# A change to a kernel

A Trainium2 kernel in Tile. Each change is traced through the code before it is run; then its result is given, and at the end why.

## The inputs

From the reference program:

~~~python
kernel_name = 'mk_sandwich_d1_jaxref_r4_2899e7'
_drawn_inputs = setup_inputs
def setup_inputs(seed: int=0):
    np.random.seed(seed)
    _w = jnp.asarray
    def _L0_attn_setup():
        import jax, jax.numpy as jnp
        import numpy as np
        B, S, DIM, HD = (64, 200, 256, 128)
        BASE = 10000.0
        def _rope(t, cos, sin):
            tr = t[..., 0::2]
            ti = t[..., 1::2]
            rr = tr * cos - ti * sin
            ri = tr * sin + ti * cos
            return jnp.stack([rr, ri], axis=-1).reshape(t.shape)
        key = jax.random.key(seed)
        ks = jax.random.split(key, 5)
        x = jax.random.normal(ks[0], (B, S, DIM), jnp.float32)
        si = DIM ** (-0.5)
        so = HD ** (-0.5)
        wq = jax.random.normal(ks[1], (HD, DIM), jnp.float32) * si
        wk = jax.random.normal(ks[2], (HD, DIM), jnp.float32) * si
        wv = jax.random.normal(ks[3], (HD, DIM), jnp.float32) * si
        wo = jax.random.normal(ks[4], (DIM, HD), jnp.float32) * so
        return {'x': x, 'wq': wq, 'wk': wk, 'wv': wv, 'wo': wo}
    _L0_attn_in = _L0_attn_setup()
    def _L0_ffn_setup():
        import jax, jax.numpy as jnp
        import numpy as np
        EPS = 1e-09
        RMS_EPS = 1e-06
        TOP_K = 2
        LOOPS = 2
        def _rmsnorm(x, w):
            var = jnp.mean(x * x, axis=-1, keepdims=True)
            return x * jax.lax.rsqrt(var + RMS_EPS) * w
        def _swiglu(x, w1, w3, w2):
            h = jax.nn.silu(x @ w1) * (x @ w3)
            return h @ w2
        key = jax.random.key(seed)
        ks = jax.random.split(key, 5)
        B, S, D, F, E = (4, 512, 256, 512, 8)
        z = jax.random.normal(ks[0], (B, S, D), dtype=jnp.float32)
        norm_w = jnp.ones((D,), dtype=jnp.float32)
        router_w = jax.random.normal(ks[1], (D, E), dtype=jnp.float32) * 0.02
        w1 = jax.random.normal(ks[2], (E, D, F), dtype=jnp.float32) * 0.02
        w3 = jax.random.normal(ks[3], (E, D, F), dtype=jnp.float32) * 0.02
        w2 = jax.random.normal(ks[4], (E, F, D), dtype=jnp.float32) * 0.02
        return {'z': z, 'norm_w': norm_w, 'router_w': router_w, 'w1': w1, 'w3': w3, 'w2': w2}
    _L0_ffn_in = _L0_ffn_setup()
    _d = {'L0_attn_x': _L0_attn_in['x'], 'L0_attn_wq': _L0_attn_in['wq'], 'L0_attn_wk': _L0_attn_in['wk'], 'L0_attn_wv': _L0_attn_in['wv'], 'L0_attn_wo': _L0_attn_in['wo'], 'L0_ffn_norm_w': _L0_ffn_in['norm_w'], 'L0_ffn_router_w': _L0_ffn_in['router_w'], 'L0_ffn_w1': _L0_ffn_in['w1'], 'L0_ffn_w3': _L0_ffn_in['w3'], 'L0_ffn_w2': _L0_ffn_in['w2']}
    _x0 = _d['L0_attn_x']
    _d['L0_attn_x'] = jax.random.normal(jax.random.fold_in(jax.random.key(seed), 1), (2, 2048, 256), dtype=_x0.dtype)
    del _x0
    return _d
def setup_inputs(seed=0):
    import zlib
    import numpy as np
    out = dict(_drawn_inputs(seed))
    spreads = {'L0_ffn_norm_w': (1.0, 0.6)}
    factors = {'L0_ffn_router_w': 4.253, 'L0_ffn_w1': 3.705, 'L0_ffn_w3': 3.655, 'L0_ffn_w2': 3.656}
    for name, (base, spread) in spreads.items():
        noise = np.random.default_rng([zlib.crc32(name.encode()), seed]).standard_normal(out[name].shape)
        drawn = base * np.exp(spread * noise) if base else spread * noise
        out[name] = jnp.asarray(drawn.astype(out[name].dtype))
    for name, factor in factors.items():
        out[name] = (out[name] * factor).astype(out[name].dtype)
    return out
~~~

## The kernel

This version passes the check below. Parts that the changes do not touch are left out, as marked.

~~~python
import itertools
import math
from contextlib import ExitStack
import concourse.bass as bass
import concourse.tile as tile
from concourse import mybir
from concourse._compat import with_exitstack
from concourse.masks import make_identity
F32 = mybir.dt.float32
I32 = mybir.dt.int32
BF16 = mybir.dt.bfloat16
AF = mybir.ActivationFunctionType
ALU = mybir.AluOpType
AX = mybir.AxisListType
PSUM = bass.MemoryType.PSUM
DRAM = bass.MemoryType.DRAM
P = 128
G = 4
# ... lines 19 to 21 left out
LOOPS = 2
TOP_K = 2
# ... lines 24 to 40 left out
):
    nc = tc.nc
    ctx.enter_context(tc.manual_schedule())
    B, S, D = x.shape
    HD = wq.shape[0]
    E, _, F = w1.shape
    ND = D // P
    NF = F // P
    TB = G * P
    NT = S // P
# ... lines 51 to 53 left out
    T = B * NT
    NX = TOP_K * T + E - 1
    SPLIT = NT + 2
    GROUPS = ((0, SPLIT), (SPLIT, T))
    NM = max(t1 - t0 for t0, t1 in GROUPS)
    FULL = TOP_K * SPLIT
    WHOLE = FULL - (E - 1)
    Z = D + E
    WE = 2 * ND * F + NF * Z
    R = D + 1
    xb = x.rearrange("b s d -> (b s) d").rearrange("(n t p) d -> n p t d", t=G, p=P)
# ... lines 65 to 68 left out
    const = ctx.enter_context(tc.tile_pool(name="const", bufs=1, **left))
    wpool = ctx.enter_context(tc.tile_pool(name="experts", bufs=1, **left))
    small = ctx.enter_context(tc.tile_pool(name="small", bufs=4, **left))
    dram = ctx.enter_context(tc.tile_pool(name="scratch", bufs=1, space=DRAM))
    bigs = [ctx.enter_context(ExitStack()) for _ in range(B)]
    x1d = [
        dram.tile([P, 2, D], F32, name=f"x1d{i}", tag=f"x1d{i}") for i in range(T // 2)
    ]
    given = [
        dram.tile([(NX + 2 * T) * P, Z if l < LOOPS - 1 else D], F32, name=f"given{l}", tag=f"given{l}")
        for l in range(LOOPS)
# ... lines 80 to 86 stand in the diff
    nc.gpsimd.memset(neg_half, -0.5)
# ... lines 88 to 96 stand in the diff
    column = const.tile([P, P], F32, name="column")
    low = const.tile([P, 1], F32, name="low")
    high = const.tile([P, TOP_K, T], F32, name="high")
    def constants():
        nc.gpsimd.affine_select(
            out=before,
            in_=ones[:, :P],
            pattern=[[1, P]],
# ... lines 105 to 107 left out
            channel_multiplier=-1,
        )
# ... lines 110 to 119 stand in the diff
            k = [n for _, n in what["pattern"]]
            if len(k) == 3:
# ... lines 122 to 127 left out
        numbers(spare, pattern=[[P, NX]], base=0, channel_multiplier=1)
        numbers(first_row, pattern=[[P, NX]], base=0, channel_multiplier=0)
        numbers(column, pattern=[[1, P]], base=0, channel_multiplier=0)
        numbers(low, pattern=[[1, 1]], base=1, channel_multiplier=1)
        numbers(
            high.rearrange("p k t -> p (k t)"),
            pattern=[[2, TOP_K], [4, T // 2], [1, 2]],
            base=0,
            channel_multiplier=0,
        )
    csum = const.tile([P, E], F32, name="csum")
    woT = const.tile([P, D + E], F32, name="woT")
    mvs = const.tile([P, 3, T, 2], F32, name="mvs")
# ... lines 141 to 153 left out
    def ln_stats(src, n, kept=None):
        st = small.tile([P, G, 6], F32, tag="ln_st", name="ln_st")
        if kept is None:
            mv = small.tile([P, G, 2], F32, tag="ln_mv", name="ln_mv")
            rstd = small.tile([P, G], F32, tag="ln_rstd", name="ln_rstd")
        else:
            k, t0 = kept
            mv = mvs[:, k, t0 : t0 + n, :]
            rstd = rds[:, k, t0 : t0 + n]
        for t in range(n):
            nc.vector.bn_stats(st[:, t, :], src[:, t, :])
            nc.vector.bn_aggr(mv[:, t, :], st[:, t, :])
        rsqrt(rstd[:, :n], mv[:, :n, 1], LN_EPS)
        return mv, rstd
# ... lines 168 to 195 left out
    def load_blocks(dst, rows, i, n, engines=(nc.sync,) * 4):
        w = D // 4
        return [
            engines[b].dma_start(
                out=dst[32 * b : 32 * (b + 1), :].rearrange("t (a d) -> t a d", d=w),
                in_=rows[i * P : (i + n) * P, b * w : (b + 1) * w].rearrange(
                    "(a t) d -> t a d", t=32
                ),
            )
            for b in range(4)
        ]
    def turn_blocks(dst, src):
        n = dst.shape[1]
        nc.vector.transpose(
# ... lines 210 to 216 stand in the diff
            self.loop, self.g, self.other = loop, g, other
            self.t0, t1 = GROUPS[g]
            self.n = t1 - self.t0
            self.ts = slice(self.t0, t1)
# ... lines 221 to 227 stand in the diff
            if 2 * i < self.n:
                nc.sync.dma_start(
# ... lines 230 to 232 left out
                self.loaded += 1
# ... lines 234 to 251 stand in the diff
            return gains[:, loop, k, t : t + 1]
        def add_first(self, loop, i, y):
# ... lines 254 to 266 stand in the diff
            def col(a):
                return a.rearrange("p (t o) -> p t o", o=1).to_broadcast(full)
            def one(tag):
                return rpool.tile([P, NM], F32, tag=tag, name=tag)[:, :n]
# ... lines 271 to 301 left out
        def logits(self):
            n = self.n
            last = self.loop - 1
# ... lines 305 to 309 left out
            y = {i: self.load_given(last, i, nc.sync) for i in range(2)}
            yield SLOT
            ms = rpool.tile([P, NM], F32, tag="fl_sd", name="ms")[:, :n]
# ... lines 313 to 325 stand in the diff
                        lg[:, part, :],
                        self.z[:, part, D:Z],
                        rms[:, part].rearrange("p (t o) -> p t o", o=1).to_broadcast([P, w, E]),
# ... lines 329 to 338 stand in the diff
                        ms[:, part], rms[:, part], 1.0 / D, RMS_EPS, ALU.mult, ALU.add
                    )
                    nc.gpsimd.tensor_tensor(rms[:, part], ms[:, part], neg_half[:, :w], ALU.pow)
# ... lines 342 to 347 left out
                if 0 <= i - 1 < n // 2:
# ... lines 349 to 358 stand in the diff
            full = [P, E, self.n]
            m = rpool.tile([P, 1, NM], F32, tag=f"{tag}_m", name=f"{tag}_m")[:, :, : self.n]
            km = rpool.tile([P, 1, NM], F32, tag="km", name="km")[:, :, : self.n]
            oh = self.tile_(f"{tag}_oh")
# ... lines 363 to 369 stand in the diff
            return m, oh
        def route(self, pool, tag):
            n = self.n
            full = [P, E, n]
# ... lines 374 to 395 left out
            for k, m in enumerate((m1, m2)):
# ... lines 397 to 407 stand in the diff
                cumf, ones[:, : E * n], pc[:, 1, :], 0.0, ALU.mult, ALU.add
# ... lines 409 to 414 left out
            def small_(tag):
                return rpool.tile([P, E, 1], F32, tag=tag, name=tag)
            first, num = small_("first"), small_("num")
            nc.vector.memset(first[:, 0:1, 0], 0.0)
            nc.vector.tensor_copy(first[:, 1:, 0], cum[:, : E - 1, n - 1])
            nc.vector.tensor_tensor(num[:, :, 0], cum[:, :, n - 1], first[:, :, 0], ALU.subtract)
            yield 3
# ... lines 422 to 439 stand in the diff
            )
# ... lines 441 to 489 left out
            nc.vector.tensor_tensor(self.at, self.at, self.within, ALU.subtract)
            self.end = end
# ... lines 492 to 505 stand in the diff
            nc.vector.tensor_reduce(count, past, AX.X, ALU.add)
            yield
            if self.g == 0:
                self.count = which = count
# ... lines 510 to 516 stand in the diff
                nc.vector.tensor_mul(count, count, ge)
# ... lines 518 to 521 left out
                of = self.other.count[:, WHOLE:]
# ... lines 523 to 526 left out
            clip = row("clip")
            nc.vector.tensor_scalar_min(clip, which, float(E - 1))
# ... lines 529 to 564 stand in the diff
                            a[:, :, t : t + c]
# ... lines 566 to 575 left out
                    one, two = (numbers[:, :, :c, v, :] for v in range(2))
                    nc.vector.tensor_tensor(one, spread_(self.at, w), same(tiles), ALU.is_equal)
                    nc.vector.tensor_tensor(
# ... lines 579 to 587 stand in the diff
                acc = self.acc[:, :, :WHOLE]
            else:
                acc = self.acc
# ... lines 591 to 593 left out
            def row(tag, kind=F32):
                return rpool.tile([P, NX - WHOLE], kind, tag=tag, name=tag)[:, :m]
            number, more, some = row("number"), row("more"), row("some")
            nc.vector.scalar_tensor_tensor(
# ... lines 598 to 633 stand in the diff
                nc.scalar.activation(
                    to[:, t, :],
                    z[:, t, :],
                    AF.Identity,
                    bias=nb[:, t : t + 1],
# ... lines 639 to 708 stand in the diff
                    rhs=self.z[:, 2 * i : 2 * i + 2, :D],
# ... lines 710 to 757 stand in the diff
            self.loop, self.i = loop, i
            self.turn = turns[loop][0 if i < WHOLE else 1]
            self.first = self.second = None
        def row(self, table):
            i = self.i - self.turn.lo
            return table[:, i : i + 1]
        def gather(self):
            k = self.i % 2
            if k == 0:
                self.xg = spool.tile([P, 2, R], F32, tag="xg", name="xg", bufs=2)
            else:
                self.xg = self.before.xg
            i = nc.gpsimd.indirect_dma_start(
# ... lines 771 to 773 left out
                in_offset=bass.IndirectOffsetOnAxis(ap=self.row(self.turn.token), axis=0),
            )
# ... lines 776 to 790 stand in the diff
        def turned(self):
            self.xT = fp.tile([P, ND, P], F32, tag="xT", name="xT", bufs=3)
            turn_blocks(self.xT, self.xb)
        def hidden(self):
# ... lines 795 to 797 left out
            p1 = ps_h.tile([P, F], F32, tag="p1", name="p1")
            p3 = ps_h.tile([P, F], F32, tag="p3", name="p3")
# ... lines 800 to 809 left out
            self.a = fp.tile([P, F], F32, tag="a", name="a")
# ... lines 811 to 817 stand in the diff
            else:
# ... lines 819 to 825 stand in the diff
                    out=gb[32 * b : 32 * (b + 1)].rearrange("t k (a d) -> t (k a) d", d=w),
                    in_=self.gd[:, b * w : (b + 1) * w].rearrange("(a t) d -> t a d", t=32),
# ... lines 828 to 834 stand in the diff
            w = Z if self.loop < LOOPS - 1 else D
            for f in range(NF):
                o = 2 * A + f * Z
                nc.tensor.matmul(
# ... lines 839 to 842 left out
                    stop=(f == NF - 1),
                )
# ... lines 845 to 851 stand in the diff
                out_offset=bass.IndirectOffsetOnAxis(ap=self.row(self.turn.to), axis=0),
# ... lines 853 to 860 left out
    jobs = [Job(l, i) for l in range(LOOPS) for i in range(NX)]
    NJ = len(jobs)
# ... lines 863 to 865 left out
        jobs[m].before = jobs[m - 1]
# ... lines 867 to 869 left out
    def fetch_rows(m, rest=()):
# ... lines 871 to 892 left out
        if kept <= min(m + AHEAD + 1, NJ - 1):
            keep()
# ... lines 895 to 904 stand in the diff
    loaded = 0
    hold = [
        bigs[b].enter_context(tc.tile_pool(name=f"seq{b}", bufs=1, **(left if b else right)))
# ... lines 908 to 911 left out
    with tc.tile_pool(name="proj1", bufs=1, **left) as p1, tc.tile_pool(
        name="proj", bufs=2, **left
    ) as pp, tc.tile_pool(name="proj_t", bufs=3, space=PSUM) as ps_t, tc.tile_pool(
# ... lines 915 to 922 left out
        xs = []
# ... lines 924 to 945 left out
        held = {}
# ... lines 947 to 972 left out
                tp = ps_t.tile([P, G, P], F32, tag="tp", name="tp_h")
# ... lines 974 to 1017 left out
                tp = ps_t.tile([P, G, P], F32, tag="tp", name="tp_qk")
# ... lines 1019 to 1027 left out
            tp = ps_t.tile([P, 3, P], F32, tag="tp", name="tp_w")
# ... lines 1029 to 1049 left out
                tp = ps_t.tile([P, ND, P], F32, tag="tp", name="tp_wo")
# ... lines 1051 to 1053 left out
                tp = ps_t.tile([P, 2, E], F32, tag="tp", name="tp_wr")
# ... lines 1055 to 1069 left out
    QG = 2
# ... lines 1071 to 1074 left out
    with tc.tile_pool(name="prob", bufs=9, **left) as pprob, tc.tile_pool(
        name="probT", bufs=4, **left
    ) as ppt, tc.tile_pool(name="att", bufs=2, **left) as pa, tc.tile_pool(
        name="att_s", bufs=NKC + 1, space=PSUM
    ) as ps_s, tc.tile_pool(name="att_t", bufs=2, space=PSUM) as ps_t, tc.tile_pool(
        name="att_o", bufs=1, space=PSUM
    ) as ps_o:
        sc, nms, s4s, prs, pts, pos, ys = {}, {}, {}, {}, {}, {}, {}
        pw = bigs[0].enter_context(tc.tile_pool(name="turned", bufs=1, **right))
# ... lines 1084 to 1094 left out
            ps = ps_t.tile([P, NF, E], F32, tag="tp", name="tp_e")
# ... lines 1096 to 1143 left out
            tp = ps_t.tile([P, 2, QG, P], F32, tag="tp", name="tp_p")
# ... lines 1145 to 1167 left out
        def leave(p):
# ... lines 1169 to 1177 left out
            for i in range(QG):
                nc.vector.tensor_reduce(rs[:, i : i + 1], s4s.pop(QG * p + i), AX.X, ALU.add)
            nc.vector.reciprocal(rs, rs)
# ... lines 1181 to 1187 stand in the diff
            nc.sync.dma_start(out=xr, in_=x2[p])
            for i in range(QG):
                py = (
                    ps_r.tile([P, Z], F32, tag="r", name="py_l")
# ... lines 1192 to 1227 left out
            yield
            nc.sync.dma_start(out=zrows(0, p), in_=y[:, :, :R])
# ... lines 1230 to 1236 stand in the diff
            if 0 <= u - NKC < NS * NP:
                exponents(u - NKC)
            p, a = divmod(u - LEAD, NS)
            if 0 <= p < NP:
                transposes(p, a)
            for gen in list(leaving):
# ... lines 1243 to 1257 stand in the diff
            if a == 0 and 0 < p <= NP:
                values(p - 1, NS - 1)
                leaving.append(leave(p - 1))
                next(leaving[-1])
                if p == NP // B:
                    bigs[0].close()
                    rpool = ctx.enter_context(tc.tile_pool(name="route", bufs=1, **right))
                    spool = ctx.enter_context(tc.tile_pool(name="rows", bufs=2, **right))
# ... lines 1266 to 1278 left out
            elif a == 5 and 0 <= p - 1 < E:
                next(scaling)
# ... lines 1281 to 1330 stand in the diff
def _rope_tables(seq, hd):
# ... lines 1332 to 1358 left out
    _, seq, _ = inputs["L0_attn_x"].shape
# ... lines 1360 to 1371 left out
~~~

## The check

Each version is built for the chip and then run in the instruction-level simulator with its race detector on. The run must end, and the outputs must be finite and agree with the reference within bounds. A version can fail by a data race, a semaphore race, a deadlock, NaN or inf, wrong values, a read of memory that it has not written, or a refusal by the build. The simulator fills memory that was never written with NaN and refuses most reads of bytes that still belong to an earlier tile. Tile gives a tile its slot at its first write; tiles of one tag take their slots in the order in which the code first writes them, while other ready work may be reordered; a deadlock over slots is found when the kernel is built.

## Change 1, to the kernel above

~~~diff
--- before.py
+++ after.py
@@ -80,7 +80,7 @@
     ]
     zd = [dram.tile([T * P, R], F32, name=f"zd{l}", tag=f"zd{l}") for l in range(LOOPS)]
     def zrows(l, i):
-        return zd[l][2 * i * P : 2 * (i + 1) * P, :].rearrange("(t p) d -> p t d", p=P)
+        return zd[l][2 * i * P : 2 * (i + 1) * P, :].rearrange("(p t) d -> p t d", p=P)
     ident = const.tile([P, P], F32, name="ident")
     make_identity(nc, ident)
     neg_half = const.tile([P, NM], F32, name="neg_half")
@@ -88,9 +88,7 @@
     ones = const.tile([P, max(P, E * NM)], F32, name="ones")
     nc.gpsimd.memset(ones, 1.0)
     before = const.tile([P, P], F32, name="before")
-    order = const.tile([P, E, NM], F32, name="order")
-    steps = const.tile([P, E, NM], F32, name="steps")
-    tiles_i = const.tile([P, NX, E], F32, name="tiles_i")
+    order = const.tile([P, E, 1], F32, name="order")
     index = const.tile([P, E], F32, name="index")
     spare = const.tile([P, NX], F32, name="spare")
     first_row = const.tile([P, NX], F32, name="first_row")
@@ -110,10 +108,6 @@
         for e in range(E):
             nc.gpsimd.memset(order[:, e, :], float(E - e))
             nc.gpsimd.memset(index[:, e : e + 1], float(e))
-        for t in range(NM):
-            nc.gpsimd.memset(steps[:, :, t], float(t * P))
-        for i in range(NX):
-            nc.gpsimd.memset(tiles_i[:, i, :], float(i))
         def numbers(dst, **what):
             n = dst.shape[1]
             i = yw.rearrange("p t e -> p (t e)")[:, :n].bitcast(I32)
@@ -210,7 +204,8 @@
             out=dst.rearrange("p c (a t) -> p a c t", t=32),
             in_=src.rearrange("p (a c d) -> p a c d", a=4, c=n),
         )
-    SLOT, HALF = 14, 7
+    SLOT, HALF = 16, 8
+    STEP = 4
     sent = [[] for _ in range(LOOPS)]
     class Turn:
         def __init__(self, loop, g, other=None):
@@ -221,7 +216,8 @@
             self.token = self.to = None
             self.lo, self.hi = (0, FULL + E - 1) if g == 0 else (WHOLE, NX)
         def rows_(self, l):
-            self.z = fp.tile([P, NM, Z], F32, tag="z", name="z", bufs=1)[:, : self.n, :]
+            z = fp.tile([P, NM, Z], F32, tag="z", name="z", bufs=1)
+            self.z, self.spare = z[:, : self.n, :], z[:, self.n :, :D]
             self.loaded, self.of_loop = 0, l
         def load(self):
             i = self.loaded
@@ -234,18 +230,21 @@
         def load_given(self, loop, i, engine, y=None):
             w = given[loop].shape[1]
             if y is None:
-                y = fp.tile([P, 4, Z], F32, tag="given", name="given", bufs=3)[:, :, :w]
+                y = fp.tile([P, 4, Z], F32, tag="given", name="given", bufs=4)[:, :, :w]
             r = NX * P + 4 * P * (self.t0 // 2 + i)
-            j = engine.dma_start(
-                out=y, in_=given[loop][r : r + 4 * P, :].rearrange("(a p) d -> p a d", p=P)
-            )
-            tc.declare_no_dep(
-                j.ins,
-                group=f"sent{loop}",
-                keep=[k.ins for k in sent[loop][: self.hi]],
-                reason="rows of the other group",
-            )
-            tc.add_to_no_dep_group(f"taken{loop}", j.ins)
+            rows = given[loop][r : r + 4 * P, :].rearrange("(p a) d -> p a d", p=P)
+            parts = [(y, rows)]
+            if isinstance(y, list):
+                parts = [(part, rows[:, 2 * t : 2 * t + 2, :]) for t, part in enumerate(y)]
+            for part, of in parts:
+                j = engine.dma_start(out=part, in_=of)
+                tc.declare_no_dep(
+                    j.ins,
+                    group=f"sent{loop}",
+                    keep=[k.ins for k in sent[loop][: self.hi]],
+                    reason="rows of the other group",
+                )
+                tc.add_to_no_dep_group(f"taken{loop}", j.ins)
             return y
         def gain(self, loop, i, k, t):
             t += self.t0 + 2 * i
@@ -254,13 +253,16 @@
             w = y.shape[2]
             for t in range(2):
                 z = self.z[:, 2 * i + t, :w]
-                nc.scalar.mul(y[:, 2 + t, :], y[:, 2 + t, :], self.gain(loop, i, 1, t))
+                second = y[:, 2 * t + 1, :]
+                nc.scalar.mul(second, second, self.gain(loop, i, 1, t))
                 nc.vector.scalar_tensor_tensor(
-                    z, y[:, t, :], self.gain(loop, i, 0, t), z, ALU.mult, ALU.add
+                    z, y[:, 2 * t, :], self.gain(loop, i, 0, t), z, ALU.mult, ALU.add
                 )
         def add_second(self, i, y):
             z = self.z[:, 2 * i : 2 * i + 2, : y.shape[2]]
-            nc.gpsimd.tensor_tensor(z, z, y[:, 2:, :], ALU.add)
+            nc.gpsimd.tensor_tensor(
+                z, z, y.rearrange("p (t k) d -> p t k d", k=2)[:, :, 1, :], ALU.add
+            )
         def first_logits(self):
             n, ts = self.n, self.ts
             full = [P, n, E]
@@ -313,13 +315,15 @@
             rms = rpool.tile([P, NM], F32, tag="fl_sh", name="rms")[:, :n]
             lg = self.lg.rearrange("p e t -> p t e")
             done, part, store = 0, None, []
-            for i in range(n // 2 + 5 + 3):
-                if store:
-                    j = store.pop(0)
+            for i in range(n // 2 + 5):
+                if i + 2 < n // 2:
+                    y[i + 2] = self.load_given(last, i + 2, nc.sync)
+                for j in store:
                     nc.sync.dma_start(
                         out=zrows(self.loop, self.t0 // 2 + j),
                         in_=self.z[:, 2 * j : 2 * j + 2, :R],
                     )
+                store = []
                 if part is not None:
                     w = part.stop - part.start
                     nc.vector.tensor_tensor(
@@ -329,10 +333,10 @@
                         ALU.mult,
                     )
                     nc.vector.tensor_copy(self.z[:, part, D], rms[:, part])
-                    store += range(part.start // 2, part.stop // 2)
+                    store = range(part.start // 2, part.stop // 2)
                     part = None
-                if 0 <= i - 4 < n // 2 and ((i - 4) % 3 == 2 or i - 4 == n // 2 - 1):
-                    part = slice(done, 2 * (i - 3))
+                if 0 <= i - 3 < n // 2 and ((i - 3) % 3 == 2 or i - 3 == n // 2 - 1):
+                    part = slice(done, 2 * (i - 2))
                     done = part.stop
                     w = part.stop - part.start
                     nc.vector.tensor_scalar(
@@ -349,10 +353,8 @@
                     self.add_second(i - 1, y.pop(i - 1))
                 if i < n // 2:
                     self.add_first(last, i, y[i])
-                    if i + 2 < n // 2:
-                        y[i + 2] = self.load_given(last, i + 2, nc.sync)
-                yield 10 if i < n // 2 else 2
-            assert not store and part is None
+                yield 9 if i < n // 2 else HALF
+            assert not store and part is None and not y
         def tile_(self, tag):
             return rpool.tile([P, E, NM], F32, tag=tag, name=tag)[:, :, : self.n]
         def first_of_largest(self, s, tag):
@@ -363,7 +365,7 @@
             nc.vector.tensor_reduce(m[:, 0, :], s.rearrange("p e t -> p t e"), AX.X, ALU.max)
             nc.vector.tensor_tensor(oh, s, m.to_broadcast(full), ALU.is_equal)
             yield 3
-            nc.vector.tensor_mul(oh, oh, order[:, :, : self.n])
+            nc.vector.tensor_mul(oh, oh, order.to_broadcast(full))
             nc.vector.tensor_reduce(km[:, 0, :], oh.rearrange("p e t -> p t e"), AX.X, ALU.max)
             nc.vector.tensor_tensor(oh, oh, km.to_broadcast(full), ALU.is_equal)
             yield 4
@@ -397,11 +399,11 @@
                 nc.vector.tensor_mul(
                     gains[:, self.loop, k, self.ts], m[:, 0, :], den[:, 0, :]
                 )
-            yield 2
+            yield 5
             pc = pool.tile([P, 2, E * NM], F32, tag=tag, name="pc")[:, :, : E * n]
             nc.tensor.matmul(pc[:, 0, :], lhsT=before, rhs=ch, start=True, stop=True)
             nc.tensor.matmul(pc[:, 1, :], lhsT=ones[:, :P], rhs=ch, start=True, stop=True)
-            yield 3
+            yield 6
             cumf = rpool.tile([P, E * NM], F32, tag="cum", name="cum")[:, : E * n]
             cum = cumf.rearrange("p (e t) -> p e t", e=E)
             nc.vector.tensor_tensor_scan(
@@ -422,18 +424,17 @@
             more, tiles = self.tile_("sco2"), small_("tiles")
             end, off, thr, to = small_("end"), small_("off"), small_("thr"), small_("to")
             rest = small_("rest")
+            steps = (
+                first_row[:, :n].rearrange("p (o t) -> p o t", o=1).to_broadcast(full)
+            )
             if self.g == 0:
                 nc.vector.tensor_scalar_add(rest, num, -float(P))
-                nc.vector.tensor_tensor(
-                    more, rest.to_broadcast(full), steps[:, :, :n], ALU.is_ge
-                )
+                nc.vector.tensor_tensor(more, rest.to_broadcast(full), steps, ALU.is_ge)
             else:
                 nc.vector.scalar_tensor_tensor(
                     rest, num, -float(P), self.other.over, ALU.add, ALU.add
                 )
-                nc.vector.tensor_tensor(
-                    more, rest.to_broadcast(full), steps[:, :, :n], ALU.is_gt
-                )
+                nc.vector.tensor_tensor(more, rest.to_broadcast(full), steps, ALU.is_gt)
             nc.vector.tensor_reduce(tiles[:, :, 0], more, AX.X, ALU.add)
             nc.vector.tensor_tensor_scan(
                 end[:, :, 0], ones[:, :E], tiles[:, :, 0], 0.0, ALU.mult, ALU.add
@@ -492,14 +493,15 @@
             yield 3
         def tables(self):
             w = self.hi - self.lo
-            where = tiles_i[:, self.lo : self.hi, :]
+            where = first_row[:, self.lo : self.hi]
             def row(tag):
                 return rpool.tile([P, NX - WHOLE + 1], F32, tag=tag, name=tag)[:, :w]
             past = rpool.tile([P, NX - WHOLE + 1, E], F32, tag="past", name="past")[:, :w]
             count, which = row(f"count{self.g}"), row("which")
+            nc.vector.tensor_scalar_mul(self.end, self.end, float(P))
             nc.vector.tensor_tensor(
                 past,
-                where,
+                where.rearrange("p (t o) -> p t o", o=1).to_broadcast([P, w, E]),
                 self.end.rearrange("p e o -> p o e").to_broadcast([P, w, E]),
                 ALU.is_ge,
             )
@@ -510,7 +512,7 @@
             else:
                 ge = row("ge")
                 nc.vector.tensor_scalar(
-                    which, where[:, :, 0], self.other.shared[:, 0, :], None, ALU.subtract
+                    which, where, 1.0 / P, self.other.shared[:, 0, :], ALU.mult, ALU.subtract
                 )
                 nc.vector.tensor_single_scalar(ge, which, float(E), ALU.is_ge)
                 nc.vector.tensor_tensor(count, count, which, ALU.subtract)
@@ -529,36 +531,44 @@
             self.expert = rpool.tile([P, w], I32, tag=f"expert{self.g}", name="expert")
             nc.vector.tensor_copy(self.expert, clip)
             yield
-        def lists(self, pool, tag):
+        def lists(self, pool, tag, keep):
             n, w, C = self.n, self.hi - self.lo, 3
             tables = self.tables()
             wide = NX - WHOLE + 1
             tiles = first_row[:, self.lo : self.hi]
             self.acc = rpool.tile([P, 2, wide], F32, tag=f"list{self.g}", name="list")[:, :, :w]
-            made = None
-            for t in range(0, n + C, C):
-                if made is not None:
-                    rows, numbers, c = made
-                    ps = pool.tile([P, 2, wide], F32, tag=tag, name="ps_l")[:, :, :w]
+            parts = -(-n // C)
+            made = {}
+            ps = None
+            for h in range(parts + (3 if keep else 2)):
+                if keep and h - 3 == parts - 1:
+                    nc.vector.tensor_copy(self.acc, ps)
+                i = h - 2
+                if 0 <= i < parts:
+                    rows, numbers, c = made.pop(i)
+                    if not keep or i == 0:
+                        ps = pool.tile([P, 2, wide], F32, tag=tag, name="ps_l")[:, :, :w]
                     pairs = [(k, j) for k in range(TOP_K) for j in range(c)]
                     for k, j in pairs:
                         nc.tensor.matmul(
                             ps,
                             lhsT=rows[:, k, j, :],
                             rhs=numbers[:, k, j],
-                            start=((k, j) == pairs[0]),
-                            stop=((k, j) == pairs[-1]),
+                            start=((k, j) == pairs[0] and (not keep or i == 0)),
+                            stop=((k, j) == pairs[-1] and (not keep or i == parts - 1)),
                         )
-                    if t == C:
-                        nc.vector.tensor_copy(self.acc, ps)
-                    else:
-                        nc.vector.tensor_add(self.acc, self.acc, ps)
-                    made = None
-                c = min(C, n - t)
-                if c > 0:
-                    rows = rpool.tile([P, TOP_K, C, P], BF16, tag="rows", name="rows", bufs=2)
+                    if not keep:
+                        yield STEP
+                        if i == 0:
+                            nc.vector.tensor_copy(self.acc, ps)
+                        else:
+                            nc.vector.tensor_add(self.acc, self.acc, ps)
+                if h < parts:
+                    t = h * C
+                    c = min(C, n - t)
+                    rows = rpool.tile([P, TOP_K, C, P], BF16, tag="rows", name="rows", bufs=3)
                     numbers = rpool.tile(
-                        [P, TOP_K, C, 2, wide], BF16, tag="numbers", name="numbers", bufs=2
+                        [P, TOP_K, C, 2, wide], BF16, tag="numbers", name="numbers", bufs=3
                     )[:, :, :, :, :w]
                     def spread_(a, size):
                         return (
@@ -579,9 +589,11 @@
                         two, one, spread_(high[:, :, self.ts], w), ALU.mult
                     )
                     nc.vector.tensor_scalar_mul(one, one, low)
-                    made = rows, numbers, c
-                next(tables, None)
-                yield 8
+                    made[h] = rows, numbers, c
+                    next(tables, None)
+                    yield 8 if keep else STEP
+                else:
+                    yield HALF
             for _ in tables:
                 pass
             if self.g == 0:
@@ -598,36 +610,45 @@
                 number, acc[:, 1, :], float(P), acc[:, 0, :], ALU.mult, ALU.add
             )
             nc.vector.tensor_scalar(more, number, -1.0, 0.0, ALU.add, ALU.max)
-            self.token, in_pair = row(f"token{self.g}", I32), row("in_pair", I32)
+            nc.vector.tensor_single_scalar(some, acc[:, 0, :], 0.0, ALU.is_gt)
+            self.token, part, of = (row(tag, I32) for tag in (f"token{self.g}", "part", "of"))
             nc.vector.tensor_copy(self.token, more)
-            nc.vector.tensor_single_scalar(in_pair, self.token, 2 * P - 1, ALU.bitwise_and)
+            nc.vector.tensor_scalar(
+                part, self.token, P - 1, 2, ALU.bitwise_and, ALU.logical_shift_left
+            )
+            nc.vector.tensor_scalar(
+                of, self.token, 7, 3, ALU.logical_shift_right, ALU.bitwise_and
+            )
+            yield 5
+            nc.vector.tensor_tensor(part, part, of, ALU.bitwise_or)
+            nc.vector.tensor_single_scalar(
+                self.token, self.token, 4 * P * (T // 2 - 1), ALU.bitwise_and
+            )
+            nc.vector.tensor_tensor(self.token, self.token, part, ALU.bitwise_or)
+            nc.vector.tensor_copy(number, self.token)
             nc.vector.tensor_single_scalar(
                 self.token, self.token, 1, ALU.logical_shift_right
             )
-            nc.vector.tensor_single_scalar(
-                self.token, self.token, T * P - 2 * P, ALU.bitwise_and
-            )
-            nc.vector.tensor_tensor(self.token, self.token, in_pair, ALU.bitwise_or)
-            yield 4
-            nc.vector.tensor_single_scalar(some, acc[:, 0, :], 0.0, ALU.is_gt)
             nc.vector.scalar_tensor_tensor(
-                number, number, float(NX * P - 1), some, ALU.add, ALU.mult
+                number, number, float(NX * P), some, ALU.add, ALU.mult
             )
             nc.vector.tensor_tensor(
                 number, number, spare[:, self.lo : self.lo + m], ALU.max
             )
             self.to = row(f"to{self.g}", I32)
             nc.vector.tensor_copy(self.to, number)
-            yield 4
-        def before(self, pool, tag):
+            yield 5
+        def before(self, pool, tag, keep=True):
             self.lg = rpool.tile([P, E, NM], F32, tag="lg", name="lg")[:, :, : self.n]
             if self.loop == 0:
                 yield from self.first_logits()
             else:
                 yield from self.logits()
             yield from self.route(pool, tag)
-            yield from self.lists(pool, tag)
-        def out_(self, i, z, x1, mv, rstd):
+            yield from self.lists(pool, tag, keep)
+        def out_(self, i, z, x1, pool=False):
+            mv, rstd = ln_stats(z, 2)
+            yield
             nb = ln_bias(mv, rstd, 2)
             to = self.z[:, 2 * i : 2 * i + 2, :D]
             for t in range(2):
@@ -639,70 +660,78 @@
                     scale=rstd[:, t : t + 1],
                 )
             yield
-            nc.vector.tensor_tensor(to, to, x1, ALU.add)
+            (nc.gpsimd if pool else nc.vector).tensor_tensor(to, to, x1, ALU.add)
             yield
             nc.sync.dma_start(out=ob[self.t0 // 2 + i], in_=to)
-            yield
         def load_x1(self, i, x1=None):
             if x1 is None:
                 x1 = fp.tile([P, 2, D], F32, tag="x1", name="x1", bufs=3)
             nc.sync.dma_start(out=x1, in_=x1d[self.t0 // 2 + i])
             return x1
-        def fetch(self):
+        def fetch(self, cost):
             self.rows_(self.loop)
             for _ in range(self.n // 2):
                 self.load()
-                yield HALF
+                yield cost
         def finish(self):
             n = self.n // 2
             y, x1, ends = {}, {}, []
-            for h in range(2 * n + 8):
+            for h in range(2 * n + 9):
                 for end in list(ends):
                     if next(end, True):
                         ends.remove(end)
+                i, odd = divmod(h - 7, 2)
+                if not odd and 0 <= i < n:
+                    ends.append(self.out_(i, self.z[:, 2 * i : 2 * i + 2, :D], x1.pop(i)))
+                    next(ends[-1])
                 i, odd = divmod(h - 5, 2)
                 if not odd and 0 <= i < n:
-                    z = self.z[:, 2 * i : 2 * i + 2, :D]
-                    ends.append(self.out_(i, z, x1.pop(i), *ln_stats(z, 2)))
-                i, odd = divmod(h - 3, 2)
-                if not odd and 0 <= i < n:
                     self.add_second(i, y.pop(i))
-                i, odd = divmod(h - 2, 2)
+                    x1[i] = self.load_x1(i)
+                i, odd = divmod(h - 4, 2)
                 if not odd and 0 <= i < n:
                     self.add_first(self.loop, i, y[i])
-                    x1[i] = self.load_x1(i)
                 i, odd = divmod(h, 2)
                 if not odd and i < n:
                     y[i] = self.load_given(self.loop, i, nc.sync)
-                yield 9
+                yield 7
             assert not ends
         def ready(self):
-            yield from self.fetch()
-            self.x1 = []
+            yield from self.fetch(5)
+            self.x1, self.diagonals = [], []
             for i in range(self.n // 2):
                 if i < 3:
                     x1 = None
-                elif i < 6:
-                    x1 = spool.tile([P, 2, D], F32, tag="xb", name="x1_b", bufs=3)
+                elif i < 5:
+                    x1 = self.spare[:, 2 * i - 6 : 2 * i - 4, :]
                 else:
                     x1 = spool.tile([P, 2, R], F32, tag="xg", name="x1_g", bufs=2)[:, :, :D]
                 self.x1.append(self.load_x1(i, x1))
-                yield HALF
+                for t in (2 * i, 2 * i + 1):
+                    if t < 9:
+                        d = (
+                            rpool.tile([P, 3, P], F32, tag="rows", name="diagonal", bufs=3)
+                            if t % 3 == 0
+                            else d
+                        )
+                        one = d[:, t % 3, :]
+                    else:
+                        d = (
+                            rpool.tile([P, 2, P], F32, tag="numbers", name="diagonal_n", bufs=3)
+                            if t % 2 == 1
+                            else d
+                        )
+                        one = d[:, 1 - t % 2, :]
+                    nc.gpsimd.tensor_scalar_mul(one, ident, self.gain(self.loop, 0, 0, t))
+                    self.diagonals.append(one)
+                yield 5
         def last(self):
             n = self.n // 2
-            y, sums, diagonals, ends = {}, {}, {}, []
+            sums, ends = [], []
             engines = (nc.sync, nc.scalar)
-            def diagonal(i):
-                d = fp.tile([P, 4, P], F32, tag="g", name="diagonal", bufs=3)
-                for k in range(2):
-                    for t in range(2):
-                        nc.gpsimd.tensor_scalar_mul(
-                            d[:, 2 * k + t, :], ident, self.gain(self.loop, i, k, t)
-                        )
-                diagonals[i] = d
-            def state(i):
-                pool, tag = ((ps_h, "p1"), (ps_h, "p3"), (ps_r, "r"))[i % 3]
-                sums[i] = pool.tile([P, 2, D], F32, tag=tag, name="sum")
+            for i in range(n):
+                pool, tag = ((ps_h, "p1"), (ps_h, "p3"))[i % 2] if i < 6 else (ps_r, "r")
+                sums.append(pool.tile([P, 2, D], F32, tag=tag, name="sum"))
                 nc.tensor.matmul(
                     sums[i],
                     lhsT=ident,
@@ -710,48 +739,50 @@
                     start=True,
                     stop=False,
                 )
-            for i in range(min(n, 3)):
-                diagonal(i)
-            for i in range(min(n, 6)):
-                state(i)
+            y = []
             for i in range(n):
-                if i < 3:
-                    b = None
+                if i < 4:
+                    part = None
                 elif i < 6:
-                    b = fp.tile([P, 4, D], F32, tag="gb", name="given_b", bufs=3)
+                    part = fp.tile([P, 4, D], F32, tag="gb", name="given_b", bufs=2)
                 else:
-                    b = fp.tile([P, 4, D], F32, tag="given", name="given", bufs=3)
-                y[i] = self.load_given(self.loop, i, engines[i % 2], b)
+                    part = [
+                        fp.tile([P, 2, D], F32, tag="g", name="given_g", bufs=2)
+                        for _ in range(2)
+                    ]
+                part = self.load_given(self.loop, i, engines[i % 2], part)
+                if i < 6:
+                    part = [part[:, :2, :], part[:, 2:, :]]
+                y.append(part)
             for i in range(n + 5):
                 for end in list(ends):
                     if next(end, True):
                         ends.remove(end)
-                if 0 <= i - 1 < n:
-                    z = sums.pop(i - 1)
-                    ends.append(self.out_(i - 1, z, self.x1[i - 1], *ln_stats(z, 2)))
                 if i < n:
-                    if i >= 6:
-                        state(i)
-                    part, d = y.pop(i), diagonals.pop(i)
                     for t in range(2):
-                        for k in range(2):
+                        second = y[i][t][:, 1, :]
+                        nc.scalar.mul(second, second, self.gain(self.loop, i, 1, t))
+                    for t in range(2):
+                        for k, lhs in enumerate((self.diagonals[2 * i + t], ident)):
                             nc.tensor.matmul(
                                 sums[i][:, t, :],
-                                lhsT=d[:, 2 * k + t, :],
-                                rhs=part[:, 2 * k + t, :],
+                                lhsT=lhs,
+                                rhs=y[i][t][:, k, :],
                                 start=False,
                                 stop=(t == 1 and k == 1),
                             )
-                    if i + 3 < n:
-                        diagonal(i + 3)
+                    ends.append(self.out_(i, sums[i], self.x1[i], i % 2 == 1))
+                    next(ends[-1])
             assert not ends
     turns = []
     for loop in range(LOOPS):
         first = Turn(loop, 0)
         turns.append((first, Turn(loop, 1, first)))
     A = ND * F
-    AHEAD = 3
-    GATHER = 6
+    AHEAD = 4
+    GATHER = 7
+    TURN = 2
+    BACK = 4
     LAG = 5
     class Job:
         def __init__(self, loop, i):
@@ -776,15 +807,21 @@
             nc.gpsimd.memset(small.tile([1, 1], F32, tag="gap", name="gap"), 0.0)
         def keep(self, other):
             n = 1 if other is None else 2
-            self.xs = dram.tile([2 * P, R], F32, tag="xs", name="xs", bufs=4)
-            nc.sync.dma_start(
-                out=self.xs[: n * P, :].rearrange("(a p) d -> p a d", p=P), in_=self.xg[:, :n, :]
-            )
+            self.xs = dram.tile([P, 2, R], F32, tag="xs", name="xs", bufs=4)
+            nc.sync.dma_start(out=self.xs[:, :n, :], in_=self.xg[:, :n, :])
         def load(self, other):
             n = 1 if other is None else 2
             xb = spool.tile([P, 2, D], F32, tag="xb", name="xb", bufs=3)
-            rms = spool.tile([P, 2, 1], F32, tag="rms", name="rms", bufs=6)
-            load_blocks(xb[:, :n, :].rearrange("p a d -> p (a d)"), self.xs, 0, n)
+            rms = spool.tile([P, 2, 1], F32, tag="rms", name="rms", bufs=8)
+            w = D // 4
+            for b in range(4):
+                for k in range(n):
+                    nc.sync.dma_start(
+                        out=xb[32 * b : 32 * (b + 1), k, :].rearrange("t (a d) -> t a d", d=w),
+                        in_=self.xs[:, k, b * w : (b + 1) * w].rearrange(
+                            "(a t) d -> t a d", t=32
+                        ),
+                    )
             nc.gpsimd.tensor_copy(rms[:, :n, :], self.xg[:, :n, D:])
             for k, job in enumerate((self, other)[:n]):
                 job.xb, job.rms = xb[:, k, :], rms[:, k, :]
@@ -811,7 +848,7 @@
             nc.scalar.activation(self.a, p1, AF.Silu, scale=self.rms)
             self.p3 = p3
         def gate(self):
-            g = fp.tile([P, F], F32, tag="g", name="g", bufs=3)
+            g = fp.tile([P, F], F32, tag="g", name="g")
             nc.vector.tensor_tensor(g, self.a, self.p3, ALU.mult)
             if self.second is None:
                 gd = self.first.gd
@@ -819,7 +856,7 @@
                 gd = self.gd = dram.tile([2 * P, F], F32, tag="gd", name="gd", bufs=5)
             nc.sync.dma_start(out=gd[:P] if self.second is not None else gd[P:], in_=g)
         def hidden_back(self):
-            gb = fp.tile([P, 2, F], F32, tag="gb", name="gb", bufs=3)
+            gb = fp.tile([P, 2, F], F32, tag="gb", name="gb")
             w = F // 4
             for b in range(4):
                 nc.sync.dma_start(
@@ -828,7 +865,7 @@
                 )
             self.gb, self.second.gb = gb[:, 0, :], gb[:, 1, :]
         def turn_hidden(self):
-            self.gT = fp.tile([P, NF, P], F32, tag="gT", name="gT", bufs=2)
+            self.gT = fp.tile([P, NF, P], F32, tag="gT", name="gT", bufs=3)
             turn_blocks(self.gT, self.gb)
         def mix(self):
             py = ps_y.tile([P, Z], F32, tag="y", name="py")
@@ -845,7 +882,7 @@
             self.py = py[:, :w]
         def give(self):
             w = self.py.shape[1]
-            y = fp.tile([P, Z], F32, tag="y", name="y", bufs=4)[:, :w]
+            y = fp.tile([P, Z], F32, tag="y", name="y", bufs=3)[:, :w]
             nc.scalar.mul(y, self.py, self.rms)
             i = nc.gpsimd.indirect_dma_start(
                 out=given[self.loop],
@@ -895,10 +932,10 @@
         for _ in range(2):
             if gathered <= min(m + GATHER, NJ - 1):
                 gather()
-        if loaded <= min(m + 2, NJ - 1):
+        if loaded <= min(m + TURN + 1, NJ - 1):
             while jobs[loaded].turn.to is None or jobs[min(loaded + 1, NJ - 1)].turn.to is None:
                 next(rest)
-            while loaded <= min(m + 2, NJ - 1):
+            while loaded <= min(m + TURN + 1, NJ - 1):
                 gather()
                 keep()
                 load()
@@ -1181,7 +1218,7 @@
             yield
             if late:
                 xr = fp.tile([P, QG, D], F32, tag="x1", name="xr_l", bufs=3)
-                y = fp.tile([P, 4, Z], F32, tag="given", name="y_l", bufs=3)[:, :QG, :]
+                y = fp.tile([P, 4, Z], F32, tag="given", name="y_l", bufs=4)[:, :QG, :]
             else:
                 xr = pa.tile([P, QG, D], F32, tag="xr", name="xr", bufs=1)
                 y = pa.tile([P, QG, Z], F32, tag="y", name="y")
@@ -1230,7 +1267,7 @@
         WHEN = {3: (0, 1), 4: (2, 3), 5: (4,), 6: (5,), 7: (6,)}
         leaving = []
         rpool = spool = None
-        first = turns[0][0].before(ps_t, "tp")
+        first = turns[0][0].before(ps_t, "tp", keep=False)
         credit = 0
         ahead = iter(range(-GATHER, 0))
         for u in range(NS * NP + LEAD + 1):
@@ -1243,15 +1280,14 @@
                 if next(gen, True):
                     leaving.remove(gen)
             if (p, a) >= (ROUTED + 1, 1):
-                credit = min(credit, 0) + 3.5
+                credit = min(credit, 0) + STEP
                 while credit > 0:
                     took = next(first, None)
                     if took is None:
                         break
                     credit -= took
                 if credit > 0:
-                    m = next(ahead, None)
-                    if m is not None:
+                    for m in itertools.islice(ahead, 1):
                         fetch_rows(m)
             if u < NS * NP:
                 score(u)
@@ -1281,50 +1317,50 @@
         assert len(leaving) == 1 and next(first, None) is None and next(ahead, None) is None
     bigs[1].close()
     fp = ctx.enter_context(tc.tile_pool(name="ffn", bufs=2, **right))
-    ps_h = ctx.enter_context(tc.tile_pool(name="ffn_h", bufs=2, space=PSUM))
-    ps_y = ctx.enter_context(tc.tile_pool(name="ffn_y", bufs=2, space=PSUM))
-    ps_r = ctx.enter_context(tc.tile_pool(name="ffn_r", bufs=2, space=PSUM))
+    ps_h = ctx.enter_context(tc.tile_pool(name="ffn_h", bufs=3, space=PSUM))
+    ps_y = ctx.enter_context(tc.tile_pool(name="ffn_y", bufs=1, space=PSUM))
+    ps_r = ctx.enter_context(tc.tile_pool(name="ffn_r", bufs=1, space=PSUM))
     credit = 0
     def advance(beside, size):
         nonlocal credit
         credit = min(credit, 0) + size
         while credit > 0:
             credit -= next(beside, credit)
-    def slot(m, beside):
+    def slot(m, beside, size):
         if 0 <= m - 1 < NJ:
             jobs[m - 1].gate()
+        if m % 2 == 0 and 0 <= m - 2 < NJ:
+            jobs[m - 2].hidden_back()
+        if 0 <= m - BACK < NJ:
+            jobs[m - BACK].turn_hidden()
         if 0 <= m - LAG - 1:
             jobs[m - LAG - 1].give()
-        if 0 <= m - LAG < NJ:
-            jobs[m - LAG].turn_hidden()
         fetch_rows(m, beside)
-        if m + 1 < NJ:
-            jobs[m + 1].turned()
-        advance(beside, HALF)
+        if m + TURN < NJ:
+            jobs[m + TURN].turned()
+        advance(beside, size / 2)
         if m < NJ:
             jobs[m].hidden()
         if 0 <= m - LAG < NJ:
             jobs[m - LAG].mix()
-        if m % 2 == 0 and 0 <= m - 2 < NJ:
-            jobs[m - 2].hidden_back()
-        advance(beside, HALF)
+        advance(beside, size / 2)
     (a0, b0), (a1, b1) = turns
     begin = LAG + 2
     plan = {
-        0: itertools.chain((4 for _ in leaving[0]), b0.before(ps_r, "r")),
-        a0.hi - 1 + begin - a1.n // 2: a1.before(ps_r, "r"),
-        NX - 1 + begin - b1.n // 2: b1.before(ps_r, "r"),
-        NX + a1.hi - 1 + begin - a1.n // 4: itertools.chain(
-            a1.fetch(), a1.finish(), b1.ready()
-        ),
+        0: (itertools.chain((4 for _ in leaving[0]), b0.before(ps_r, "r")), 11),
+        a0.hi - 1 + begin - a1.n // 2: (a1.before(ps_r, "r"), SLOT),
+        NX - 1 + begin - b1.n // 2: (b1.before(ps_r, "r"), SLOT),
+        NX + a1.hi - 1 + begin - 2 * a1.n // 2 : (a1.fetch(SLOT), SLOT),
+        NX + a1.hi - 1 + begin: (itertools.chain(a1.finish(), b1.ready()), SLOT),
     }
-    beside = iter(())
-    jobs[0].turned()
+    beside, size = iter(()), SLOT
+    for m in range(TURN):
+        jobs[m].turned()
     for m in range(NJ + LAG + 1):
         if m in plan:
             assert next(beside, None) is None
-            beside = plan[m]
-        slot(m, beside)
+            beside, size = plan[m]
+        slot(m, beside, size)
     for _ in beside:
         pass
     b1.last()
~~~

### Trace

Step 1, the diff in order.
- `zrows` goes from `(t p)` to `(p t)`.
- `order` shrinks to `[P, E, 1]`; `steps` and `tiles_i` go, with their memsets.
- `SLOT, HALF` become 16, 8; `STEP = 4` is new; `rows_` adds `self.spare`.
- `load_given` views four rows per partition as `(p a)`, can take a list of parts, and uses `bufs=4`.
- `add_first` and `add_second` take choice k of tile t at index 2t+k.
- `logits` is retimed; `first_of_largest` broadcasts `order`; `route` takes `first_row` for `steps`.
- `tables` scales `self.end` by P; `lists` runs two steps behind, with optional PSUM accumulation.
- The token and destination integers are computed anew from `number`.
- `out_`, `fetch`, `finish`, `ready` and `last` are rebuilt.
- `keep`/`load` use a `[P, 2, R]` scratch; `g`, `gb`, `gT`, `y` change buffer counts; the PSUM pools become 3/1/1; `slot` and `plan` are retimed.

Step 2, constants. S = 2048, NT = 16, T = 32, E = 8, NX = 71, SPLIT = 18, NM = 18, WHOLE = 29, D = 256, F = 512, Z = 264, R = 257. Group 0 has 18 tiles, group 1 has 14.

Step 3, removed tables. Does `first_row` stand in for `steps` and `tiles_i`? `numbers(first_row, pattern=[[P, NX]], base=0, channel_multiplier=0)` gives 128·i. `steps[:, :, t]` held t·128, the same value. `past` now compares 128·i with `self.end`, which the line before multiplies by P, so the order is kept. `which` is `where * (1/P)` minus `shared`, exact because 1/128 is a power of two. Closed by those two multiplications.

Step 4, the new layout of z. `zrows` puts tile t (0 or 1 of pair i), partition p, at row 256·i + 2p + t of `zd`. A gather must therefore name 256·i + 2p + t.

Step 5, the new layout of `given`. `rows` is `rearrange("(p a) d -> p a d", p=P)`, so index a of partition p of pair i is row 512·i + 4p + a past NX·P. `add_first` takes `y[:, 2 * t, :]` with gain k = 0 and `y[:, 2 * t + 1, :]` with gain k = 1. So a must be 2t + k, and a scatter must name 512·i + 4p + 2t + k.

Step 6, do the integers yield that? `two` is `one` times `high`, and `number` is `acc[:, 1, :] * P + acc[:, 0, :]`, where `low` is p + 1. The table is filled by `pattern=[[2, TOP_K], [4, T // 2], [1, 2]]` over `p (k t)`. Its value is 2k + 4i + t. No hunk touches that call: the hunk at line 110 ends before it, and the next one begins at line 210.
So `more` = `number - 1` = 512·i + 256·k + 128·t + p. Bit 7 is t and bit 8 is k.
The removed code agrees: `in_pair` masked with 255 to get 128t + p, and the shifted word masked with `T * P - 2 * P` dropped k, giving 256i + 128t + p.

Step 7, the new words by hand. `part` = (token & 127) << 2 = 4p. `of` = (token >> 7) & 3 = 2k + t. OR gives 4p + 2k + t. The mask `4 * P * (T // 2 - 1)` is 7680, which keeps 512·i. The sum is 512·i + 4p + 2k + t, and `number` takes it. The shift right by one gives token = 256·i + 2p + k.
The needed values were 2t + k and t. The two low bits are exchanged.

Step 8, four trips for i = 0, p = 5.
- t=0, k=0: token 10, to 20. Needed 10 and 20.
- t=1, k=1: token 11, to 23. Needed 11 and 23.
- t=1, k=0: word 128 + 5; `of` = 1; token 10, to 21. Needed 11 and 22.
- t=0, k=1: word 256 + 5; `of` = 2; token 11, to 22. Needed 10 and 21.
So the list position given to the expert chosen first by tile 1's token gathers tile 0's token, and its result lands in tile 0's second-choice place. The second choice of tile 0 is likewise applied to tile 1's token and lands in that token's first-choice place.

Step 9, could a later line undo the exchange? The expert of a list position comes from `count`/`clip`, built from the true routing of (t, k). `gain` reads `gains` by its own k and t, which are unaltered. The gather row and the scatter row agree with each other, so each slot holds the right token's rows through the wrong expert. Only when both tokens' exchanged choices name the same expert does it cancel. Tokens of neighbouring tiles are independent draws, so about seven in eight differ. The order of k and t in `high` would have had to become [1], [4], [2]; it has not.

Step 10, does this give NaN or an unwritten read instead? For each i and p the four values of `of` still cover 0 to 3, so all rows that `load_given` reads are written, and tokens stay in range. The result is finite.

Step 11, could the build stop first? PSUM: p1 and p3 at 2048 bytes, three each, are six banks; y and r add one each; eight in all. In `last`, i = 0 to 5 uses three p1 and three p3, i = 6 uses r. It fits.
`diagonal` is 1536 bytes, equal to `rows`; nine tiles fill three. `diagonal_n` is 1024 bytes against 1032 for `numbers`, and t = 9 to 13 opens three. `self.spare` has 18 − 14 = 4 tiles, and i = 3, 4 takes 0:2 and 2:4. `given` gives four, `gb` two, `g` two, which is i = 0–3, 4–5, 6.
SBUF growth: one `given` (4224) and one `gT` (2048) against one `g` (2048), one `gb` (4096) and one `y` (1056) removed. The sum falls there.

Step 12, asserts over time. At m = 40 the b0 routing has had 440 credits, against 14 tiles in 5 parts at about 8 each plus short route steps. `a1.fetch(SLOT)` costs 9·16 = 144 over 18 slots. `lists` with `keep` runs h to parts + 2, where the copy out at h − 3 = parts − 1 is reached. The costs of the attention-side `first` and `ahead` depend in part on lines left out, and no fault shows.

Step 13, engine legality of new reads. GpSimd takes `ident` and `gains`, both SBUF, in the diagonals. In `out_` its add takes `to` and `x1`, SBUF as well, while the PSUM `z` goes to ScalarE and VectorE. That respects the rule in the Trainium skill's PSUM page that GpSimd cannot touch PSUM.

Step 14, weighing. The exchange of t and k in Step 7 is certain on every schedule and affects half of the expert choices in both loops, with gate weights scaled to matter. No race, deadlock or refusal was found ahead of it. The forecast is a run that ends with finite outputs that differ from the reference.

Verdict before the run: it gives wrong values (chance of passing: 4 in 100).

### Result

The version deadlocked.

~~~text
DeadlockException: Deadlock detected!
Tile g_12237 (needed by I-12238, InstTensorTensor from kernel.py::852) is waiting for a slot of tag 'g' (without tag= or offset=, a tile's tag is its name) of pool 'ffn' (bufs=2); all of that tag's slots are held by g_12150, g_12193.
Tile x1_g_12145 (needed by I-12146, InstDMACopy from kernel.py::669) is waiting for a slot of tag 'xg' of pool 'rows' (bufs=2); all of that tag's slots are held by x1_g_12140, xg_12040.
Tile a_12308 (needed by I-12309, InstActivation from kernel.py::848) is waiting for a slot of tag 'a' (without tag= or offset=, a tile's tag is its name) of pool 'ffn' (bufs=2); all of that tag's slots are held by a_12230, a_12271.
If the tiles on a line above must be live at the same time, raise bufs= for their tag or give some of them another tag.
  line 1404, in kernel: with tile.TileContext(nc) as tc:
~~~

## Trying a fix

Two faults. In `ready`, the loads of i = 5 and 6 take tag 'xg' (bufs=2). x1_g_12140 replaces the older pair; x1_g_12145 needs xg_12040, likely the last job's rows. Its `keep` falls due at m = 136 and its `load` at 137, but the costs 189 + 35 + 30 = 254 at 16 a slot from m = 120 put the `ready` load near 135. `keep` sits behind that blocked load on nc.sync. Gate stores stop there too: g_12150 and g_12193 stay held, g_12237 waits, then a_12308. The retimed plan and `elif i < 5` set it off. One load must leave 'xg': an 'xb' slot fits and is free by then, without more space. Separately, Steps 6 to 8 hold: `high` must weigh k by 1 and t by 2.

~~~diff
--- before.py
+++ after.py
@@ -126,5 +126,5 @@
         numbers(
             high.rearrange("p k t -> p (k t)"),
-            pattern=[[2, TOP_K], [4, T // 2], [1, 2]],
+            pattern=[[1, TOP_K], [4, T // 2], [2, 2]],
             base=0,
             channel_multiplier=0,
@@ -705,6 +705,8 @@
                 elif i < 5:
                     x1 = self.spare[:, 2 * i - 6 : 2 * i - 4, :]
+                elif i < 6:
+                    x1 = spool.tile([P, 2, R], F32, tag="xg", name="x1_g", bufs=2)[:, :, :D]
                 else:
-                    x1 = spool.tile([P, 2, R], F32, tag="xg", name="x1_g", bufs=2)[:, :, :D]
+                    x1 = spool.tile([P, 2, D], F32, tag="xb", name="x1_b", bufs=3)
                 self.x1.append(self.load_x1(i, x1))
                 for t in (2 * i, 2 * i + 1):
~~~

The last `xg` is no longer asked for, so `keep` can run. Two 'xb' slots remain for the final jobs: the pair at 139 takes one freed by turned job 134, job 141 one freed by job 138, so no cycle forms. No space is added. With the new weights the word is 512i + 4p + 2t + k and the token 256i + 2p + t. The risk is another wait in `last`, or a race that the deadlock hid, and the left-out body of `numbers`. Chance of passing: 66 in 100.

The patched version passed the check.

The run confirms that the patched version builds and agrees with the reference in the simulator; it was not run on a chip. The patch cures the fault. Neither hunk ran alone. "One load must leave 'xg'" is too strong: delaying it past the last `keep` and `load` would also do. The `xb` pairing rests on left-out lines. Given up: one of three `xb` slots for the final rows. i = 5 still borrows `xg` early.

## Why change 1 failed

The rule is Tile's: a tile frees its slot only after all its accessors, so a load placed in the code before one of those accessors, on the same queue and with that queue kept in code order, as `tc.manual_schedule()` does here, must not need that slot.

Timing protected these lines before the change. `finish` yielded 26·9 = 234, `fetch` 7·7 = 49 and the first six loads 6·7 = 42. With `a1.fetch` at 9·7 = 63 ahead of them that is 388 credits, at 14 a slot from slot 116: the one `xg` load came near slot 143, after every row had been kept and loaded.

The second rule is of layout: a scattered row number must equal the place at which the reader's view looks. The old `(a p)` view had choice k of tile t at 2k + t, which `high` gave. The new view has it at 2t + k, so the table has to change with it.

On a chip. The build stops while the instructions are being ordered, so no program exists and nothing reaches a chip.

The trace in hindsight. No step visited the `xg` tag. Step 11 counted `diagonal`, `self.spare`, `given`, `gb` and `g`, but not `tag="xg", name="x1_g", bufs=2`. Step 12 said "no fault shows" after costing b0's routing and `a1.fetch(SLOT)` and following `lists`; it did not cost `finish` or `ready`. Adding up the printed yields against `plan` and the `kept` and `loaded` conditions would have shown the borrow ahead of reads still to come.

Step 14's "No race, deadlock or refusal was found" rested on that gap, and its forecast of a run that ends with finite outputs was false: the build stopped. Step 11's space tally also left out the third buffers of `rows` and `numbers` (1536 and 1032 bytes) and the constants removed.

The exchange in Step 7 is a real second fault by the arithmetic, but no run showed it alone: the build stopped before any value was computed. The patched version does not have it: `pattern=[[1, TOP_K], [4, T // 2], [2, 2]]` makes the low bits 2t + k.

To carry over. When a change paces work by credits and that work borrows a ring used by the main loop, add up the yields to find the slot of the borrow, and check that no access to the tile whose slot it takes stands behind the borrow, on the same queue or through work that waits for it. An access on another queue that does not wait for the borrow may still come later in the code.
